# Group-norm statistics setup: where the moments tile is cleared, and the start-up constant and statistics semaphore counts that follow from it

A Trainium2 kernel in raw Bass, reviewed for correctness before it was run.

## The reference

~~~python
import numpy as np
import jax
import jax.numpy as jnp
def _softmax(x, axis=-1):
    return jax.nn.softmax(x, axis=axis)
def _gelu(x):
    return jax.nn.gelu(x, approximate=True)
def _silu(x):
    return jax.nn.silu(x)
def _sigmoid(x):
    return jax.nn.sigmoid(x)
def _layernorm(x, axis=-1, eps=1e-5):
    m = jnp.mean(x, axis=axis, keepdims=True)
    v = jnp.var(x, axis=axis, keepdims=True)
    return (x - m) / jnp.sqrt(v + eps)
def _scatter_add(tgt, idx, src, axis=0):
    return tgt.at[idx].add(src)
def _segment_sum(src, seg, n):
    return jax.ops.segment_sum(src, seg, n)
kernel_name = 'mk_conv_preact_d1_conv_nchw256_efd0a5'
def setup_inputs(seed: int = 0):
    np.random.seed(seed)
    _w = jnp.asarray
    def _rec_inputs():
        import jax
        import jax.numpy as jnp
        _gk = jax.random.key(seed)
        x = -0.0003957 + 1 * jax.random.normal(jax.random.fold_in(_gk, 1), (16, 256, 56, 56), jnp.float32)
        return x
    x = _rec_inputs()
    def _L0_conv_setup():
        import jax, jax.numpy as jnp
        import numpy as np
        OFFSETS8 = ((0, 1), (0, -1), (1, 0), (-1, 0), (1, 1), (1, -1), (-1, 1), (-1, -1))
        DIRS = 8
        key = jax.random.key(seed)
        k1, k2, k3, k4 = jax.random.split(key, 4)
        B, C, H, W = (16, 256, 56, 56)
        x = jax.random.normal(k1, (B, C, H, W), dtype=jnp.float32)
        dw_weight = jax.random.normal(k2, (C, 1, 3, 3), dtype=jnp.float32) * 0.1
        pw_weight = jax.random.normal(k3, (DIRS * C, C), dtype=jnp.float32) * 0.05
        pw_bias = jax.random.normal(k4, (DIRS * C,), dtype=jnp.float32) * 0.01
        return {'x': x, 'dw_weight': dw_weight, 'pw_weight': pw_weight, 'pw_bias': pw_bias}
    _L0_conv_all = _L0_conv_setup()
    _L0_conv_in = {k: v for k, v in _L0_conv_all.items() if k in ('dw_weight', 'pw_weight', 'pw_bias', )}
    del _L0_conv_all
    return {
        "x": x,
        "L0_conv_dw_weight": _L0_conv_in["dw_weight"],
        "L0_conv_pw_weight": _L0_conv_in["pw_weight"],
        "L0_conv_pw_bias": _L0_conv_in["pw_bias"],
    }
def reference(x, L0_conv_dw_weight, L0_conv_pw_weight, L0_conv_pw_bias):
    import jax
    import jax.numpy as jnp
    def _L0_conv_ref(x, dw_weight, pw_weight, pw_bias):
        import jax, jax.numpy as jnp
        import numpy as np
        OFFSETS8 = ((0, 1), (0, -1), (1, 0), (-1, 0), (1, 1), (1, -1), (-1, 1), (-1, -1))
        DIRS = 8
        B, C, H, W = x.shape
        h = jax.lax.conv_general_dilated(x, dw_weight, window_strides=(1, 1), padding=((1, 1), (1, 1)), dimension_numbers=('NCHW', 'OIHW', 'NCHW'), feature_group_count=C)
        h = jax.nn.gelu(h, approximate=False)
        maps = jnp.einsum('bchw,oc->bohw', h, pw_weight) + pw_bias[None, :, None, None]
        maps = maps.reshape(B, DIRS, C, H, W)
        out = jnp.zeros_like(x)
        for i, (dx, dy) in enumerate(OFFSETS8):
            diff = jnp.roll(x, shift=(dy, dx), axis=(-2, -1)) - x
            out = out + maps[:, i] * diff
        return out
    def _gn(v, G=32, eps=1e-5):
        B_, C_, H_, W_ = v.shape
        g = v.reshape(B_, G, C_ // G, H_, W_)
        m = jnp.mean(g, axis=(2, 3, 4), keepdims=True)
        s = jnp.var(g, axis=(2, 3, 4), keepdims=True)
        return ((g - m) / jnp.sqrt(s + eps)).reshape(v.shape)
    def _ln_c(v, eps=1e-6):
        m = jnp.mean(v, axis=1, keepdims=True)
        s = jnp.var(v, axis=1, keepdims=True)
        return (v - m) / jnp.sqrt(s + eps)
    def _ln_t(v, eps=1e-5):
        m = jnp.mean(v, axis=-1, keepdims=True)
        s = jnp.var(v, axis=-1, keepdims=True)
        return (v - m) / jnp.sqrt(s + eps)
    def _to_tokens(v):
        B_, C_, H_, W_ = v.shape
        return v.reshape(B_, C_, H_ * W_).transpose(0, 2, 1)
    def _from_tokens(t, like):
        B_, C_, H_, W_ = like.shape
        return t.transpose(0, 2, 1).reshape(B_, C_, H_, W_)
    x = x + _L0_conv_ref(_gn(x), L0_conv_dw_weight, L0_conv_pw_weight, L0_conv_pw_bias)
    return x
_drawn_inputs = setup_inputs
def setup_inputs(seed=0):
    import zlib
    import numpy as np
    out = dict(_drawn_inputs(seed))
    spreads = {}
    factors = {}
    for name, (base, spread) in spreads.items():
        noise = np.random.default_rng([zlib.crc32(name.encode()), seed]).standard_normal(out[name].shape)
        drawn = base * np.exp(spread * noise) if base else spread * noise
        out[name] = jnp.asarray(drawn.astype(out[name].dtype))
    for name, factor in factors.items():
        out[name] = (out[name] * factor).astype(out[name].dtype)
    return out
~~~

## The kernel before

This version passed the check below.

~~~python
import concourse.bass as bass
from concourse import mybir
from contextlib import ExitStack
def preact_directional_conv(nc, x, pw_t, pw_b, dw, out):
    F32, F32R = mybir.dt.float32, mybir.dt.float32r
    ALU, ACT, AX = mybir.AluOpType, mybir.ActivationFunctionType, mybir.AxisListType
    P = 128
    B, C, H, W = x.shape
    HALVES = C // P
    DIRS = 8
    ROWS = 8
    TILES = H // ROWS
    PX = ROWS * W
    HP, WP = H + 2, W + 2
    TR = ROWS + 2
    PLANE = HP * WP
    GROUP = 8
    EPS = 1e-5
    STEPS = 2 * TILES
    BODIES = B // 2
    BANK = 512
    E3 = (ROWS + 1) * WP
    E1 = ROWS * WP
    PAIRS = ((0, 1, 1, WP), (2, 3, 3, 1), (4, 7, 0, WP + 1), (6, 5, 2, WP - 1))
    NP = len(PAIRS)
    TAPS_PE = ((0, 1, 2, 3), (0, 1, 2, 3))
    TAPS_DVE = tuple(tuple(t for t in range(9) if t not in pe) for pe in TAPS_PE)
    ND = max(len(t) for t in TAPS_PE)
    def taps_before(n, g):
        return n * (len(TAPS_DVE[0]) + len(TAPS_DVE[1])) + sum(len(t) for t in TAPS_DVE[:g])
    PAIRS_BODY = STEPS * HALVES * NP
    GROUPS = [q % 3 for q in range(PAIRS_BODY - 1)] + [1]
    def last_user(q):
        p = q - 1
        while GROUPS[p % PAIRS_BODY] != GROUPS[q]:
            p -= 1
        return p
    x_src = x.rearrange("b (g p) h w -> b g p h w", p=P)
    out_dst = out.rearrange("b (g p) h w -> b p g (h w)", p=P)
    ctx = ExitStack()
    with ctx:
        def sb(name, shape, dt=F32):
            return ctx.enter_context(nc.sbuf_tensor(name, shape, dt))
        def sem(name):
            return ctx.enter_context(nc.semaphore(name))
        def window(base, dims):
            return bass.AP(base.tensor, base.offset, [list(base.ap[0])] + [list(d) for d in dims])
        GUARD = 2
        xpad_t = [sb(f"xpad{i}", [P, GUARD + HALVES * PLANE]) for i in range(2)]
        xpad = [t[:, GUARD:].rearrange("p (g r c) -> p g r c", g=HALVES, c=WP) for t in xpad_t]
        xn = [sb(f"xn{i}", [P, HALVES, TR, WP]) for i in range(2)]
        xhi = [sb(f"xhi{i}", [P, HALVES, TR, WP], F32R) for i in range(2)]
        xlo = [sb(f"xlo{i}", [P, HALVES, TR, WP], F32R) for i in range(2)]
        hid = [sb(f"hid{i}", [P, HALVES, PX]) for i in range(2)]
        hhi = [sb(f"hhi{i}", [P, HALVES, PX], F32R) for i in range(2)]
        hlo = [sb(f"hlo{i}", [P, HALVES, PX], F32R) for i in range(2)]
        ediff = [sb(f"ediff{i}", [P, 3 * E3 + E1]) for i in range(2)]
        acc = [sb(f"acc{i}", [P, 2, PX]) for i in range(2)]
        outb = [sb(f"outb{i}", [P, HALVES, PX]) for i in range(2)]
        w_raw = xpad_t[1][:, 0:HALVES * DIRS * C].rearrange("p (k m) -> p k m", k=HALVES)
        w_hi = sb("w_hi", [P, HALVES, DIRS * C], F32R)
        w_lo = sb("w_lo", [P, HALVES, DIRS * C], F32R)
        dw_f = sb("dw_f", [P, HALVES, 9])
        dw_hi = sb("dw_hi", [P, HALVES, 9], F32R)
        dw_lo = sb("dw_lo", [P, HALVES, 9])
        diag_hi = sb("diag_hi", [P, HALVES, ND, P], F32R)
        diag_lo = sb("diag_lo", [P, HALVES, ND, P], F32R)
        ident = sb("ident", [P, P])
        pb_f = sb("pb_f", [P, HALVES, DIRS])
        zeros = sb("zeros", [P, HALVES, 1, WP])
        neg_half = sb("neg_half", [P, HALVES])
        bn = sb("bn", [P, HALVES, TILES, 6])
        moments = sb("moments", [P, 32])
        mom_t = sb("mom_t", [P, 32])
        sums = sb("sums", [P, 4])
        mean_t = sb("mean_t", [P, 32])
        dev_t = sb("dev_t", [P, 32])
        devs_t = sb("devs_t", [P, 32])
        mean_b = sb("mean_b", [P, 32])
        devs_b = sb("devs_b", [P, 32])
        var_eps = sb("var_eps", [P, HALVES])
        neg_mean = sb("neg_mean", [P, HALVES])
        rstd = [sb(f"rstd{i}", [P, HALVES]) for i in range(2)]
        shift = [sb(f"shift{i}", [P, HALVES]) for i in range(2)]
        bias = [sb(f"bias{i}", [P, HALVES, DIRS]) for i in range(2)]
        psum = ctx.enter_context(nc.psum_tensor("psum", [P, 8, BANK], F32))
        def conv_bank(g):
            return psum[:, g, 0:PX]
        def maps(q):
            b = 2 + 2 * GROUPS[q % PAIRS_BODY]
            return psum[:, b:b + 2, 0:PX]
        weights_in = sem("weights_in")
        x_in = [sem(f"x_in{i}") for i in range(2)]
        out_sent = [sem(f"out_sent{i}") for i in range(2)]
        consts = sem("consts")
        split = sem("split")
        stat = sem("stat")
        scales = sem("scales")
        wraps = sem("wraps")
        xn_s = sem("xn_s")
        xhi_s = sem("xhi_s")
        xlo_s = sem("xlo_s")
        conv_s = sem("conv_s")
        tap_s = sem("tap_s")
        gelu_s = sem("gelu_s")
        hhi_s = sem("hhi_s")
        hlo_s = sem("hlo_s")
        ediff_s = sem("ediff_s")
        maps_s = sem("maps_s")
        biased_s = sem("biased_s")
        prod_s = sem("prod_s")
        acc_s = sem("acc_s")
        fold_s = sem("fold_s")
        final_s = sem("final_s")
        PROD0, ACC0, FINAL0 = NP, NP - 1, HALVES
        STAT = HALVES * TILES + 13
        CONSTS_FIRST, CONSTS = 5, 8
        block = ctx.enter_context(nc.Block())
        def loop(engine, body):
            with engine.Fori(0, BODIES - 1) as i:
                body(i * STEPS, i * 2, False)
            body((BODIES - 1) * STEPS, (BODIES - 1) * 2, True)
        @block.sync
        def _(sp):
            def load_image(b, par):
                for g in range(HALVES):
                    sp.dma_start(xpad[par][:, g, 1:H + 1, 1:W + 1], x_src[b, g]).then_inc(x_in[par], 16)
            load_image(0, 0)
            sp.dma_start(dw_f[:], dw.rearrange("(g p) t -> p g t", p=P)).then_inc(weights_in, 16)
            sp.dma_start(pb_f[:], pw_b).then_inc(weights_in, 16)
            sp.dma_start(w_raw, pw_t.rearrange("(k p) m -> p k m", p=P)).then_inc(weights_in, 16)
            sp.wait_ge(split, 2)
            def body(n0, b0, last):
                for nl in range(STEPS):
                    t, par = nl % TILES, (nl // TILES) % 2
                    if t == 0 and not (last and nl):
                        sp.wait_ge(final_s, n0 * 2 + nl * 2 + FINAL0)
                        load_image(b0 + par + 1, 1 - par)
                    sp.wait_ge(final_s, n0 * 2 + (nl * 2 + 2 + FINAL0))
                    sp.dma_start(out_dst[b0 + par, :, :, t * PX:(t + 1) * PX],
                                 outb[nl % 2][:]).then_inc(out_sent[nl % 2], 16)
            loop(sp, body)
            for par in range(2):
                sp.wait_ge(out_sent[par], 16 * B * TILES // 2)
        @block.gpsimd
        def _(pool):
            nc.gpsimd.memset(ident[:], 0.0).then_inc(consts, 1)
            pool.wait_ge(consts, 1)
            nc.gpsimd.affine_select(out=ident[:], in_=ident[:], compare_op=ALU.not_equal, fill=1.0, base=0,
                                    pattern=[[-1, P]], channel_multiplier=1).then_inc(consts, 1)
            nc.gpsimd.memset(neg_half[:], -0.5).then_inc(consts, 1)
            nc.gpsimd.memset(zeros[:], 0.0).then_inc(consts, 1)
            nc.gpsimd.memset(moments[:], 0.0).then_inc(consts, 1)
            nc.gpsimd.memset(xpad_t[0][:, 0:GUARD], 0.0).then_inc(consts, 1)
            for par in range(2):
                nc.gpsimd.memset(xn[par][:], 0.0).then_inc(consts, 1)
            pool.wait_ge(split, 2)
            nc.gpsimd.memset(xpad_t[1][:, 0:GUARD], 0.0).then_inc(consts, 1)
            pool.sem_inc(final_s, FINAL0)
            def norm_scales(j, par):
                pool.wait_ge(stat, j * STAT + STAT)
                nc.gpsimd.tensor_tensor(rstd[par][:], var_eps[:], neg_half[:], ALU.pow).then_inc(scales, 1)
                pool.wait_ge(scales, j * 3 + 1)
                nc.gpsimd.tensor_tensor(shift[par][:], neg_mean[:], rstd[par][:], ALU.mult).then_inc(scales, 1)
                nc.gpsimd.tensor_tensor(bias[par][:], pb_f[:], window(rstd[par][:], [[1, HALVES], [0, DIRS]]),
                                        ALU.mult).then_inc(scales, 1)
            def split_x(n, nl):
                par = nl % 2
                pool.wait_ge(xhi_s, n + 1)
                nc.gpsimd.tensor_tensor(xlo[par][:], xn[par][:], xhi[par][:].bitcast(F32),
                                        ALU.subtract).then_inc(xlo_s, 1)
            def split_h(n, nl):
                par = nl % 2
                pool.wait_ge(hhi_s, n + 1)
                nc.gpsimd.tensor_tensor(hlo[par][:], hid[par][:], hhi[par][:].bitcast(F32),
                                        ALU.subtract).then_inc(hlo_s, 1)
            def differences(n, nl, b, g):
                t, par = nl % TILES, (nl // TILES) % 2
                top = GUARD + g * PLANE + t * ROWS * WP
                above = xpad_t[par][:, top - 1:top]
                center = xpad_t[par][:, top + WP:top + WP + 1]
                left = xpad_t[par][:, top + WP - 1:top + WP]
                if t == 0 and g == 0:
                    pool.wait_ge(wraps, b * 4 + 4)
                pool.wait_ge(prod_s, n * 2 * NP + (g * NP - NP + PROD0))
                nc.gpsimd.tensor_tensor(
                    window(ediff[g][:, 0:1], [[E3, 3], [1, E3]]), window(above, [[1, 3], [1, E3]]),
                    window(center, [[0, 3], [1, E3]]), ALU.subtract).then_inc(ediff_s, 1)
                nc.gpsimd.tensor_tensor(
                    ediff[g][:, 3 * E3:], window(left, [[1, E1]]), window(center, [[1, E1]]),
                    ALU.subtract).then_inc(ediff_s, 1)
            def finish(n, nl, g):
                t, par = nl % TILES, (nl // TILES) % 2
                if g == 0:
                    pool.wait_ge(out_sent[nl % 2], (n - nl) * 8 + 16 * (nl // 2))
                pool.wait_ge(acc_s, n * 2 * (NP - 1) + (g + 1) * (NP - 1) + ACC0)
                o = outb[nl % 2][:, g, :]
                nc.gpsimd.tensor_tensor(o, acc[g][:, 0, :], acc[g][:, 1, :], ALU.subtract).then_inc(fold_s, 1)
                pool.wait_ge(fold_s, n * 2 + g + 1)
                o = o.rearrange("p (r c) -> p r c", c=W)
                nc.gpsimd.tensor_tensor(o, o, xpad[par][:, g, t * ROWS + 1:(t + 1) * ROWS + 1, 1:W + 1],
                                        ALU.add).then_inc(final_s, 1)
            norm_scales(0, 0)
            split_x(0, 0)
            split_x(1, 1)
            differences(0, 0, 0, 0)
            split_h(0, 0)
            split_x(2, 2)
            def body(n0, b0, last):
                for nl in range(STEPS):
                    t, par, n = nl % TILES, nl // TILES, n0 + nl
                    for g in range(HALVES):
                        if g == 0:
                            differences(n, nl, b0 + par, 1)
                            if not (last and nl + 1 >= STEPS):
                                split_h(n + 1, nl + 1)
                        else:
                            if not (last and nl + 1 >= STEPS):
                                differences(n + 1, nl + 1, b0 + (nl + 1) // TILES, 0)
                            if not (last and nl + 3 >= STEPS):
                                split_x(n + 3, nl + 3)
                            if t == 3 and not (last and par):
                                norm_scales(b0 + par + 1, 1 - par)
                        finish(n, nl, g)
            loop(pool, body)
        @block.scalar
        def _(act):
            def wrap(b, par):
                act.wait_ge(x_in[par], (b - par) * 16 + 32)
                v = xpad[par]
                nc.scalar.copy(v[:, :, 1:H + 1, 0:1], v[:, :, 1:H + 1, W:W + 1]).then_inc(wraps, 1)
                nc.scalar.copy(v[:, :, 1:H + 1, W + 1:WP], v[:, :, 1:H + 1, 1:2]).then_inc(wraps, 1)
                act.wait_ge(wraps, b * 4 + 2)
                nc.scalar.copy(v[:, :, 0:1, :], v[:, :, H:H + 1, :]).then_inc(wraps, 1)
                nc.scalar.copy(v[:, :, H + 1:HP, :], v[:, :, 1:2, :]).then_inc(wraps, 1)
            def normalise(nl, b):
                t, par, ip = nl % TILES, nl % 2, (nl // TILES) % 2
                r0, r1 = (1 if t == 0 else 0), (TR - 1 if t == TILES - 1 else TR)
                if t == 0:
                    nc.scalar.copy(xn[par][:, :, 0:1, :], zeros[:]).then_inc(xn_s, 1)
                    act.wait_ge(scales, b * 3 + 3)
                if t == TILES - 1:
                    nc.scalar.copy(xn[par][:, :, TR - 1:TR, :], zeros[:]).then_inc(xn_s, 1)
                for g in range(HALVES):
                    nc.scalar.activation(
                        xn[par][:, g, r0:r1, 1:W + 1], xpad[ip][:, g, t * ROWS + r0:t * ROWS + r1, 1:W + 1],
                        ACT.Identity, bias=shift[ip][:, g:g + 1], scale=rstd[ip][:, g:g + 1]).then_inc(xn_s, 1)
            def split_x_hi(nl, b):
                t, par = nl % TILES, nl % 2
                act.wait_ge(xn_s, b * (2 * TILES + 2) + (2 * (t + 1) + 1 + (t == TILES - 1)))
                nc.scalar.copy(xhi[par][:], xn[par][:]).then_inc(xhi_s, 1)
            def gelu(n, nl, g):
                act.wait_ge(tap_s, taps_before(n, g + 1))
                nc.scalar.activation(hid[nl % 2][:, g, :], conv_bank(g), ACT.Gelu).then_inc(gelu_s, 1)
            def split_h_hi(n, nl):
                act.wait_ge(gelu_s, n * 2 + 2)
                nc.scalar.copy(hhi[nl % 2][:], hid[nl % 2][:]).then_inc(hhi_s, 1)
            def add_bias(n0, q, k):
                ip, g = (q // (2 * NP * TILES)) % 2, (q // NP) % 2
                for side in range(2):
                    d = PAIRS[k][side]
                    act.wait_ge(maps_s, n0 * (4 * NP) + (2 * q + side + 1))
                    m = maps(q)[:, side, :]
                    nc.scalar.activation(m, m, ACT.Identity, bias=bias[ip][:, g, d:d + 1],
                                         scale=rstd[ip][:, g:g + 1]).then_inc(biased_s, 1)
            wrap(0, 0)
            act.wait_ge(consts, CONSTS)
            normalise(0, 0)
            split_x_hi(0, 0)
            normalise(1, 0)
            split_x_hi(1, 0)
            gelu(0, 0, 0)
            gelu(0, 0, 1)
            split_h_hi(0, 0)
            normalise(2, 0)
            split_x_hi(2, 0)
            gelu(1, 1, 0)
            def body(n0, b0, last):
                for nl in range(STEPS):
                    t, par, n = nl % TILES, nl // TILES, n0 + nl
                    more = lambda k: not (last and nl + k >= STEPS)
                    b3 = b0 + (nl + 3) // TILES
                    q = nl * 2 * NP
                    add_bias(n0, q, 0)
                    if more(1):
                        gelu(n + 1, nl + 1, 1)
                    add_bias(n0, q + 1, 1)
                    if more(1):
                        split_h_hi(n + 1, nl + 1)
                    add_bias(n0, q + 2, 2)
                    if more(3):
                        normalise(nl + 3, b3)
                    add_bias(n0, q + 3, 3)
                    if more(3):
                        split_x_hi(nl + 3, b3)
                    add_bias(n0, q + 4, 0)
                    if more(2):
                        gelu(n + 2, nl + 2, 0)
                    add_bias(n0, q + 5, 1)
                    if t == 2 and not (last and par):
                        wrap(b0 + par + 1, 1 - par)
                    add_bias(n0, q + 6, 2)
                    add_bias(n0, q + 7, 3)
            loop(act, body)
        @block.vector
        def _(dve):
            def image_stats(b, par, first, count):
                for c in range(first, first + count):
                    g, t = divmod(c, TILES)
                    if c == 0:
                        dve.wait_ge(x_in[par], (b - par) * 16 + 32)
                    nc.vector.bn_stats(bn[:, g, t, :], xpad[par][:, g, 1 + t * ROWS:1 + (t + 1) * ROWS, 1:W + 1]
                                       ).then_inc(stat, 1)
            def group_stats(b):
                done = [HALVES * TILES]
                def then(ins):
                    ins.then_inc(stat, 1)
                    done[0] += 1
                def wait():
                    dve.wait_ge(stat, b * STAT + done[0])
                by8 = lambda v: v.rearrange("p (a e) -> p a e", e=GROUP)
                wide = lambda v: window(v, [[1, 32 // GROUP], [0, GROUP]])
                wait()
                for g in range(HALVES):
                    then(nc.vector.bn_aggr(moments[:, 2 * g:2 * g + 2], bn[:, g, :, :].rearrange("p t s -> p (t s)")))
                wait()
                then(nc.vector.transpose(mom_t[:], moments[:]))
                wait()
                then(nc.vector.reduce_sum(sums[:], by8(mom_t[:]), axis=AX.X))
                wait()
                then(nc.vector.tensor_scalar(by8(mean_t[:]), wide(sums[:]), 1.0 / GROUP, None, ALU.mult))
                wait()
                then(nc.vector.tensor_tensor(dev_t[:], mom_t[:], mean_t[:], ALU.subtract))
                wait()
                then(nc.vector.tensor_tensor(dev_t[:], dev_t[:], dev_t[:], ALU.mult))
                wait()
                then(nc.vector.reduce_sum(sums[:], by8(dev_t[:]), axis=AX.X))
                wait()
                then(nc.vector.tensor_scalar(by8(devs_t[:]), wide(sums[:]), 1.0 / GROUP, None, ALU.mult))
                wait()
                then(nc.vector.transpose(mean_b[:], mean_t[:]))
                then(nc.vector.transpose(devs_b[:], devs_t[:]))
                wait()
                then(nc.vector.scalar_tensor_tensor(var_eps[:], mean_b[:, 1:4:2], EPS, devs_b[:, 0:3:2],
                                                    ALU.add, ALU.add))
                then(nc.vector.tensor_scalar(neg_mean[:], mean_b[:, 0:3:2], -1.0, None, ALU.mult))
            def multiply(n0, q, k):
                m, g = q // NP, (q // NP) % 2
                if k == 0:
                    dve.wait_ge(ediff_s, n0 * 4 + (2 * m + 2))
                    dve.wait_ge(final_s, n0 * 2 + (m - 1 + FINAL0))
                dve.wait_ge(biased_s, n0 * (4 * NP) + (2 * q + 2))
                _, _, e, step = PAIRS[k]
                diff = window(ediff[g][:, e * E3 + 1:e * E3 + 2], [[step, 2], [WP, ROWS], [1, W]])
                a = maps(q).rearrange("p s (r c) -> p s r c", c=W)
                to = acc[g][:].rearrange("p s (r c) -> p s r c", c=W) if k == 0 else a
                nc.vector.tensor_tensor(to, a, diff, ALU.mult).then_inc(prod_s, 1)
            def accumulate(n0, q, k):
                m, g = q // NP, (q // NP) % 2
                dve.wait_ge(prod_s, n0 * (2 * NP) + (q + 1 + PROD0))
                if k > 1:
                    dve.wait_ge(acc_s, n0 * 2 * (NP - 1) + (m * (NP - 1) + k - 1 + ACC0))
                nc.vector.tensor_tensor(acc[g][:], maps(q), acc[g][:], ALU.add).then_inc(acc_s, 1)
            def tap(n, nl, g, j):
                if j >= len(TAPS_DVE[g]):
                    return
                ky, kx = divmod(TAPS_DVE[g][j], 3)
                if j == 0:
                    dve.wait_ge(conv_s, n * 2 + (g + 1))
                else:
                    dve.wait_ge(tap_s, taps_before(n, g) + j)
                bank = conv_bank(g).rearrange("p (r c) -> p r c", c=W)
                nc.vector.scalar_tensor_tensor(
                    bank, xn[nl % 2][:, g, ky:ky + ROWS, kx:kx + W], dw_f[:, g, TAPS_DVE[g][j]:TAPS_DVE[g][j] + 1],
                    bank, ALU.mult, ALU.add).then_inc(tap_s, 1)
            dve.wait_ge(consts, CONSTS_FIRST)
            image_stats(0, 0, 0, HALVES * TILES)
            group_stats(0)
            dve.wait_ge(weights_in, 48)
            nc.vector.tensor_copy(w_hi[:], w_raw).then_inc(split, 1)
            dve.wait_ge(split, 1)
            nc.vector.tensor_tensor(w_lo[:], w_raw, w_hi[:].bitcast(F32), ALU.subtract).then_inc(split, 1)
            nc.vector.tensor_copy(dw_hi[:], dw_f[:]).then_inc(split, 1)
            dve.wait_ge(split, 3)
            nc.vector.tensor_tensor(dw_lo[:], dw_f[:], dw_hi[:].bitcast(F32), ALU.subtract).then_inc(split, 1)
            dve.wait_ge(split, 4)
            for g in range(HALVES):
                for j, t in enumerate(TAPS_PE[g]):
                    for diag, w in ((diag_hi, dw_hi[:].bitcast(F32)), (diag_lo, dw_lo[:])):
                        nc.vector.tensor_scalar(diag[:, g, j, :], ident[:], w[:, g, t:t + 1], None,
                                                ALU.mult).then_inc(split, 1)
            dve.sem_inc(prod_s, PROD0)
            dve.sem_inc(acc_s, ACC0)
            for n in range(2):
                for g in range(HALVES):
                    for j in range(9):
                        tap(n, n, g, j)
            MEASURE = {(1, 1): 3, (2, 0): 4, (2, 1): 4, (3, 0): 3}
            def body(n0, b0, last):
                for nl in range(STEPS):
                    t, par, n = nl % TILES, nl // TILES, n0 + nl
                    first = 0
                    for g in range(HALVES):
                        q = (nl * 2 + g) * NP
                        taps = not (last and nl + 2 >= STEPS)
                        def beside(j):
                            if taps:
                                tap(n + 2, nl + 2, g, j)
                        measure = MEASURE.get((t, g), 0) if not (last and par) else 0
                        done = sum(v for k, v in MEASURE.items() if k < (t, g))
                        multiply(n0, q, 0)
                        if measure:
                            image_stats(b0 + par + 1, 1 - par, done, measure)
                        multiply(n0, q + 1, 1)
                        beside(0)
                        accumulate(n0, q + 1, 1)
                        beside(1)
                        multiply(n0, q + 2, 2)
                        beside(2)
                        accumulate(n0, q + 2, 2)
                        beside(3)
                        multiply(n0, q + 3, 3)
                        beside(4)
                        accumulate(n0, q + 3, 3)
                        for j in range(5, 9):
                            beside(j)
                        if (t, g) == (3, 0) and not (last and par):
                            group_stats(b0 + par + 1)
            loop(dve, body)
        @block.tensor
        def _(pe):
            def conv(n, nl, g):
                par, bank = nl % 2, conv_bank(g)
                pe.wait_ge(xhi_s, n + 1)
                if not (isinstance(n, int) and n == 0):
                    pe.wait_ge(gelu_s, n * 2 + (g - 1))
                def products(diag, xs, start, stop):
                    for j, t in enumerate(TAPS_PE[g]):
                        ky, kx = divmod(t, 3)
                        last = nc.tensor.matmul(bank, diag[:, g, j, :], xs[par][:, g, ky:ky + ROWS, kx:kx + W],
                                                start=start and j == 0, stop=stop and j == len(TAPS_PE[g]) - 1)
                    return last
                products(diag_hi, xhi, True, False)
                products(diag_lo, xhi, False, False)
                pe.wait_ge(xlo_s, n + 1)
                products(diag_hi, xlo, False, True).then_inc(conv_s, 1)
            def pointwise(n0, n, nl, q, k):
                par, g = nl % 2, (q // NP) % 2
                p = last_user(q)
                if p % NP == 0:
                    pe.wait_ge(prod_s, n0 * (2 * NP) + (p + 1 + PROD0))
                else:
                    pe.wait_ge(acc_s, n0 * 2 * (NP - 1) + ((p // NP) * (NP - 1) + p % NP + ACC0))
                if g == 0 and k == 0:
                    pe.wait_ge(hhi_s, n + 1)
                for side in range(2):
                    col = PAIRS[k][side] * C + g * P
                    steps = [(w, hhi, kk) for kk in range(HALVES) for w in (w_hi, w_lo)]
                    steps += [(w_hi, hlo, kk) for kk in range(HALVES)]
                    for s, (w, h, kk) in enumerate(steps):
                        if g == 0 and k == 0 and side == 0 and s == 2 * HALVES:
                            pe.wait_ge(hlo_s, n + 1)
                        last = nc.tensor.matmul(maps(q)[:, side, :], w[:, kk, col:col + P], h[par][:, kk, :],
                                                start=s == 0, stop=s == len(steps) - 1)
                    last.then_inc(maps_s, 1)
            pe.wait_ge(split, 4 + 2 * sum(len(t) for t in TAPS_PE))
            for n in range(2):
                for g in range(HALVES):
                    conv(n, n, g)
            def body(n0, b0, last):
                for nl in range(STEPS):
                    n = n0 + nl
                    for g in range(HALVES):
                        q = (nl * 2 + g) * NP
                        pointwise(n0, n, nl, q, 0)
                        if not (last and nl + 2 >= STEPS):
                            conv(n + 2, nl + 2, g)
                        for k in range(1, NP):
                            pointwise(n0, n, nl, q + k, k)
            loop(pe, body)
def kernel(x, L0_conv_dw_weight, L0_conv_pw_weight, L0_conv_pw_bias):
    import numpy as np
    import concourse.bacc as bacc
    from concourse.bass_utils import run_bass_kernel_spmd
    x = np.ascontiguousarray(x)
    arrays = {
        "x": x,
        "pw_t": np.ascontiguousarray(np.asarray(L0_conv_pw_weight).T),
        "pw_b": np.ascontiguousarray(np.asarray(L0_conv_pw_bias).reshape(8, -1, 128).transpose(2, 1, 0)),
        "dw": np.ascontiguousarray(L0_conv_dw_weight).reshape(x.shape[1], 9),
    }
    nc = bacc.Bacc("TRN2", target_bir_lowering=False, num_devices=1)
    args = {k: nc.dram_tensor(k, a.shape, mybir.dt.from_np(a.dtype), kind="ExternalInput").ap()
            for k, a in arrays.items()}
    out = nc.dram_tensor("out", x.shape, mybir.dt.float32, kind="ExternalOutput").ap()
    preact_directional_conv(nc, out=out, **args)
    r = run_bass_kernel_spmd(nc, [arrays], core_ids=[0])
    return r.results[0]["out"]
~~~

## The change

The change lets the vector engine start the first image's statistics as soon as the image has landed, without first waiting for a series of GpSimd memsets. The unused columns of `moments` are now cleared by the vector engine inside `group_stats`, next to the `bn_aggr` calls that fill the other columns. `STAT` grows by one per image and `CONSTS` shrinks by one to match. The vector engine waits for `ident` only just before it builds the diagonal matrices.

~~~diff
--- before.py
+++ after.py
@@ -112,10 +112,10 @@
         acc_s = sem("acc_s")
         fold_s = sem("fold_s")
         final_s = sem("final_s")
         PROD0, ACC0, FINAL0 = NP, NP - 1, HALVES
-        STAT = HALVES * TILES + 13
-        CONSTS_FIRST, CONSTS = 5, 8
+        STAT = HALVES * TILES + 14
+        CONSTS = 7
         block = ctx.enter_context(nc.Block())
         def loop(engine, body):
             with engine.Fori(0, BODIES - 1) as i:
                 body(i * STEPS, i * 2, False)
@@ -149,9 +149,8 @@
             nc.gpsimd.affine_select(out=ident[:], in_=ident[:], compare_op=ALU.not_equal, fill=1.0, base=0,
                                     pattern=[[-1, P]], channel_multiplier=1).then_inc(consts, 1)
             nc.gpsimd.memset(neg_half[:], -0.5).then_inc(consts, 1)
             nc.gpsimd.memset(zeros[:], 0.0).then_inc(consts, 1)
-            nc.gpsimd.memset(moments[:], 0.0).then_inc(consts, 1)
             nc.gpsimd.memset(xpad_t[0][:, 0:GUARD], 0.0).then_inc(consts, 1)
             for par in range(2):
                 nc.gpsimd.memset(xn[par][:], 0.0).then_inc(consts, 1)
             pool.wait_ge(split, 2)
@@ -320,8 +319,9 @@
                     dve.wait_ge(stat, b * STAT + done[0])
                 by8 = lambda v: v.rearrange("p (a e) -> p a e", e=GROUP)
                 wide = lambda v: window(v, [[1, 32 // GROUP], [0, GROUP]])
                 wait()
+                then(nc.vector.memset(moments[:, 2 * HALVES:], 0.0))
                 for g in range(HALVES):
                     then(nc.vector.bn_aggr(moments[:, 2 * g:2 * g + 2], bn[:, g, :, :].rearrange("p t s -> p (t s)")))
                 wait()
                 then(nc.vector.transpose(mom_t[:], moments[:]))
@@ -372,9 +372,8 @@
                 bank = conv_bank(g).rearrange("p (r c) -> p r c", c=W)
                 nc.vector.scalar_tensor_tensor(
                     bank, xn[nl % 2][:, g, ky:ky + ROWS, kx:kx + W], dw_f[:, g, TAPS_DVE[g][j]:TAPS_DVE[g][j] + 1],
                     bank, ALU.mult, ALU.add).then_inc(tap_s, 1)
-            dve.wait_ge(consts, CONSTS_FIRST)
             image_stats(0, 0, 0, HALVES * TILES)
             group_stats(0)
             dve.wait_ge(weights_in, 48)
             nc.vector.tensor_copy(w_hi[:], w_raw).then_inc(split, 1)
@@ -383,8 +382,9 @@
             nc.vector.tensor_copy(dw_hi[:], dw_f[:]).then_inc(split, 1)
             dve.wait_ge(split, 3)
             nc.vector.tensor_tensor(dw_lo[:], dw_f[:], dw_hi[:].bitcast(F32), ALU.subtract).then_inc(split, 1)
             dve.wait_ge(split, 4)
+            dve.wait_ge(consts, 2)
             for g in range(HALVES):
                 for j, t in enumerate(TAPS_PE[g]):
                     for diag, w in ((diag_hi, dw_hi[:].bitcast(F32)), (diag_lo, dw_lo[:])):
                         nc.vector.tensor_scalar(diag[:, g, j, :], ident[:], w[:, g, t:t + 1], None,
~~~

## The check

The check is the build for the chip, then a run in the instruction-level simulator with its race detector on. The run must end, and the outputs must be finite and agree with the reference within bounds. The ways it can end:

A. it passes
B. a data race: two accesses to the same memory (SBUF, PSUM or DRAM) that nothing orders, a PSUM bank conflict among them
C. a semaphore race: a wait that different increments can meet, or an increment or clear that is not ordered with a wait and can change what the wait sees
D. deadlock or hang: instructions wait on each other for ever, whether the build finds the cycle, the simulator stops, or the run times out
E. NaN or inf turns up in an output or on the way
F. wrong values: finite, but they differ from the reference by more than the check allows
G. a read of memory that was never written or still holds another tile's data, or an access out of bounds
H. the build refuses the kernel: no space, an operand or instruction that the hardware rules do not allow, or a check of the builder such as low-precision accumulation
I. the chip stops the program with an error

## The review, before the run

**Counts on `stat`.** `image_stats` gives 14 increments per image (`MEASURE` sums to 3+4+4+3). `group_stats` now gives 1 memset, 2 `bn_aggr`, transpose, reduce, scale, subtract, square, reduce, scale, 2 transposes, `var_eps` and `neg_mean`, which is 14. The total of 28 equals `STAT = HALVES * TILES + 14`. The `wait()` after `bn_aggr` asks for 17, which covers the memset. `norm_scales` waits for `j * STAT + STAT`. Safe.

**`moments`.** The memset covers columns 4 to 31 and `bn_aggr` covers 0 to 3, so the transpose reads 32 written columns. For the next image, the memset overwrites bytes that the old transpose read. That transpose was waited on through `stat` in the previous call. Safe.

**Counts on `consts`.** The order is now ident 1, affine_select 2, neg_half 3, zeros 4, guard0 5, xn0 6, xn1 7, then guard1 8 after `split`. ACT's `CONSTS = 7` still covers `zeros` and both `xn` tiles. `dve.wait_ge(consts, 2)` covers the finished `ident` before `diag_hi` and `diag_lo` read it. Only Pool increments this semaphore, in order. Safe.

**What the removed `dve.wait_ge(consts, CONSTS_FIRST)` also ordered.** It stood before every `stat` and `split` increment, so any engine waiting on those inherited "the first five Pool memsets are complete". The readers of those memsets are:

- `zeros` and the `xn` borders: ACT has its own wait on 7. DVE and Pool reach `xn` through `xhi_s` or `conv_s`, which follow it. Safe.
- The guard of `xpad_t[0]`: Pool reads it in `differences(0, 0, 0, 0)`, after `split_x(0, 0)` waited on `xhi_s`, which follows ACT's wait on 7. Safe.
- The guard of `xpad_t[1]`: read much later, after Pool waited on its own later `scales` increments. Unchanged.
- `ident`: the new wait on 2. Safe.
- `neg_half`: written by `nc.gpsimd.memset(neg_half[:], -0.5).then_inc(consts, 1)` as increment 3. It is read by Pool in `nc.gpsimd.tensor_tensor(rstd[par][:], var_eps[:], neg_half[:], ALU.pow)`.

**The least trusted place is that last pair.** Before the first `pow`, Pool executes three waits: `consts >= 1`, `split >= 2` and `stat >= 28`. The first proves only the ident memset.

In the old version `stat >= 27` implied DVE had seen `consts >= 5`, so the path memset → consts → DVE → stat → Pool existed. Now DVE reaches both `split` 2 and `stat` 28 having waited only on `x_in`, `weights_in` and its own semaphores. Its first `consts` wait comes after `dve.wait_ge(split, 4)`. No semaphore path therefore runs from the `neg_half` memset to the first `pow`.

Only program order on Pool remains. The kernel does not rely on that elsewhere: it waits on `consts` 1 between memset and `affine_select` of `ident`, on `scales` between `rstd` and `shift`, and on `fold_s` between the fold and the final add. All three are same-engine, same-partition dependencies. The Trainium skill's GPSIMD Engine Reference also says completion gates only what waits on the semaphore and does not hold back the next Pool instruction.

In time the memset finishes long before the image has landed, so the values would be right. A detector that works on ordering would still report a write and a read of `neg_half` with nothing between them. Later `pow` calls are ordered by `scales`.

**Other.** The SBUF footprint is unchanged. The memset is a plain fp32 SBUF write. `w_raw` reuse still waits on `split` 2. PSUM use is untouched. No new wait cycle appears, because DVE now waits for less and later.

The remaining doubt is whether the detector accepts Pool program order across the five intervening memsets.

A 0.28, B 0.65, C 0.02, D 0.01, E 0.01, F 0.01, G 0.01, H 0.01, I 0.00

Forecast: B.

## The result

The version failed with a data race.

~~~text
RaceCondition: Single-core race (core 0)
READ(neg_half) without proper synchronization with prior op WRITE(neg_half) which is Pool instruction #8, but this READ is only synchronized with Pool instructions through #5.
Prior Instruction I-247 :  PL Memset out=[dt.float32@neg_half_set:[[2, 128], [1, 2]]] mode=Const constant=3204448256  update:S[consts]++1
Current Instruction I-256 :  PL TensorTensor wait:S[stat]>=28 out=[dt.float32@rstd0_set:[[2, 128], [1, 2]]] in=[dt.float32@var_eps_set:[[2, 128], [1, 2]], dt.float32@neg_half_set:[[2, 128], [1, 2]]] op=AluOpType.pow  update:S[scales]++1
~~~

## The repair

A later version passed the same check. Against the failing version:

~~~diff
--- before.py
+++ after.py
@@ -90,10 +90,12 @@
             b = 2 + 2 * GROUPS[q % PAIRS_BODY]
             return psum[:, b:b + 2, 0:PX]
         weights_in = sem("weights_in")
+        small_in = sem("small_in")
         x_in = [sem(f"x_in{i}") for i in range(2)]
         out_sent = [sem(f"out_sent{i}") for i in range(2)]
         consts = sem("consts")
         split = sem("split")
+        taps_split = sem("taps_split")
         stat = sem("stat")
         scales = sem("scales")
         wraps = sem("wraps")
@@ -126,8 +128,8 @@
                 for g in range(HALVES):
                     sp.dma_start(xpad[par][:, g, 1:H + 1, 1:W + 1], x_src[b, g]).then_inc(x_in[par], 16)
             load_image(0, 0)
-            sp.dma_start(dw_f[:], dw.rearrange("(g p) t -> p g t", p=P)).then_inc(weights_in, 16)
-            sp.dma_start(pb_f[:], pw_b).then_inc(weights_in, 16)
+            sp.dma_start(dw_f[:], dw.rearrange("(g p) t -> p g t", p=P)).then_inc(small_in, 16)
+            sp.dma_start(pb_f[:], pw_b).then_inc(small_in, 16)
             sp.dma_start(w_raw, pw_t.rearrange("(k p) m -> p k m", p=P)).then_inc(weights_in, 16)
             sp.wait_ge(split, 2)
             def body(n0, b0, last):
@@ -153,8 +155,6 @@
             nc.gpsimd.memset(xpad_t[0][:, 0:GUARD], 0.0).then_inc(consts, 1)
             for par in range(2):
                 nc.gpsimd.memset(xn[par][:], 0.0).then_inc(consts, 1)
-            pool.wait_ge(split, 2)
-            nc.gpsimd.memset(xpad_t[1][:, 0:GUARD], 0.0).then_inc(consts, 1)
             pool.sem_inc(final_s, FINAL0)
             def norm_scales(j, par):
                 pool.wait_ge(stat, j * STAT + STAT)
@@ -199,10 +199,15 @@
                 o = o.rearrange("p (r c) -> p r c", c=W)
                 nc.gpsimd.tensor_tensor(o, o, xpad[par][:, g, t * ROWS + 1:(t + 1) * ROWS + 1, 1:W + 1],
                                         ALU.add).then_inc(final_s, 1)
+            pool.wait_ge(consts, CONSTS)
+            pool.wait_ge(small_in, 32)
             norm_scales(0, 0)
             split_x(0, 0)
             split_x(1, 1)
             differences(0, 0, 0, 0)
+            pool.wait_ge(split, 2)
+            nc.gpsimd.memset(xpad_t[1][:, 0:GUARD], 0.0).then_inc(consts, 1)
+            pool.wait_ge(consts, CONSTS + 1)
             split_h(0, 0)
             split_x(2, 2)
             def body(n0, b0, last):
@@ -375,20 +380,21 @@
                     bank, ALU.mult, ALU.add).then_inc(tap_s, 1)
             image_stats(0, 0, 0, HALVES * TILES)
             group_stats(0)
-            dve.wait_ge(weights_in, 48)
-            nc.vector.tensor_copy(w_hi[:], w_raw).then_inc(split, 1)
-            dve.wait_ge(split, 1)
-            nc.vector.tensor_tensor(w_lo[:], w_raw, w_hi[:].bitcast(F32), ALU.subtract).then_inc(split, 1)
-            nc.vector.tensor_copy(dw_hi[:], dw_f[:]).then_inc(split, 1)
-            dve.wait_ge(split, 3)
-            nc.vector.tensor_tensor(dw_lo[:], dw_f[:], dw_hi[:].bitcast(F32), ALU.subtract).then_inc(split, 1)
-            dve.wait_ge(split, 4)
+            dve.wait_ge(small_in, 32)
+            nc.vector.tensor_copy(dw_hi[:], dw_f[:]).then_inc(taps_split, 1)
+            dve.wait_ge(taps_split, 1)
+            nc.vector.tensor_tensor(dw_lo[:], dw_f[:], dw_hi[:].bitcast(F32), ALU.subtract).then_inc(taps_split, 1)
+            dve.wait_ge(taps_split, 2)
             dve.wait_ge(consts, 2)
             for g in range(HALVES):
                 for j, t in enumerate(TAPS_PE[g]):
                     for diag, w in ((diag_hi, dw_hi[:].bitcast(F32)), (diag_lo, dw_lo[:])):
                         nc.vector.tensor_scalar(diag[:, g, j, :], ident[:], w[:, g, t:t + 1], None,
-                                                ALU.mult).then_inc(split, 1)
+                                                ALU.mult).then_inc(taps_split, 1)
+            dve.wait_ge(weights_in, 16)
+            nc.vector.tensor_copy(w_hi[:], w_raw).then_inc(split, 1)
+            dve.wait_ge(split, 1)
+            nc.vector.tensor_tensor(w_lo[:], w_raw, w_hi[:].bitcast(F32), ALU.subtract).then_inc(split, 1)
             dve.sem_inc(prod_s, PROD0)
             dve.sem_inc(acc_s, ACC0)
             for n in range(2):
@@ -463,10 +469,11 @@
                         last = nc.tensor.matmul(maps(q)[:, side, :], w[:, kk, col:col + P], h[par][:, kk, :],
                                                 start=s == 0, stop=s == len(steps) - 1)
                     last.then_inc(maps_s, 1)
-            pe.wait_ge(split, 4 + 2 * sum(len(t) for t in TAPS_PE))
+            pe.wait_ge(taps_split, 2 + 2 * sum(len(t) for t in TAPS_PE))
             for n in range(2):
                 for g in range(HALVES):
                     conv(n, n, g)
+            pe.wait_ge(split, 2)
             def body(n0, b0, last):
                 for nl in range(STEPS):
                     n = n0 + nl
~~~

## Which parts matter

Each of these was run through the same check:

- only the part of the repair at lines 93 to 93 (from `x_in = [sem(f"x_in{i}") for i in range(2)]`) of the failing version: failed with a data race, as before
- only the part of the repair at lines 206 to 206 (from `split_h(0, 0)`) of the failing version: failed with a data race, as before
- the repair without its part at lines 156 to 202 (from `pool.wait_ge(split, 2)`) of the failing version: failed with a data race, as before
- the repair without its part at lines 206 to 206 (from `split_h(0, 0)`) of the failing version: passed the check
- the repair without its part at lines 378 to 391 (from `dve.wait_ge(weights_in, 48)`) of the failing version: deadlocked ("DeadlockException: Deadlock detected! / simulate(): machine quiescent with 17 timeline(s) still parked — deadlock: /   core 0 I-1149: parked on SemWait { wait: SyncWait { sync_type: semaphore, id: 116, ant_name: Some("tap_s"), wait_mode: sem_ge_imm, wait_value: Some(5), wait_reg: None }, receive_overhead_ns: 8 }")
- the repair without its part at lines 466 to 470 (from `pe.wait_ge(split, 4 + 2 * sum(len(t) for t in TAPS_PE))`) of the failing version: deadlocked ("DeadlockException: Deadlock detected! / simulate(): machine quiescent with 26 timeline(s) still parked — deadlock: /   core 0 I-10001: parked on SemWait { wait: SyncWait { sync_type: semaphore, id: 126, ant_name: Some("final_s"), wait_mode: sem_ge_reg, wait_value: None, wait_reg: Some("SP_tmp_84") }, receive_overhead_ns: 0 }")

## Why

**The fault.** Pool writes `neg_half` with `nc.gpsimd.memset(neg_half[:], -0.5).then_inc(consts, 1)`, the third increment of `consts`. Pool reads it in the first `norm_scales(0, 0)`, as the exponent of `nc.gpsimd.tensor_tensor(rstd[par][:], var_eps[:], neg_half[:], ALU.pow)`. Both run on the same engine, and no semaphore path joins them.

Before that read Pool performs three waits. `pool.wait_ge(consts, 1)` covers only the `ident` memset. `pool.wait_ge(split, 2)` and `pool.wait_ge(stat, j * STAT + STAT)`, with a value of 28, cover what the vector engine knew when it made those increments.

In the earlier version the vector engine began with `dve.wait_ge(consts, CONSTS_FIRST)`, a wait for 5. Every later `stat` increment therefore carried "consts has reached 5" back to Pool, and the third increment was included. That wait looked as though it existed only for the vector engine's reads of `ident` and its use of `moments`, but it also ordered Pool's own read.

The change deleted it. On the way to `stat` 28 the vector engine now waits only on `x_in` and on its own `stat`. On the way to `split` 2 it adds only `weights_in` and its own `split`. The new `dve.wait_ge(consts, 2)` stands after `dve.wait_ge(split, 4)`, too late to pass anything back, and 2 would not cover the third increment in any case.

The message agrees: the write is Pool instruction #8, and the read, shown with `wait:S[stat]>=28`, is synchronised only through #5. The runs do not show which printed instruction is #5, but the `ident` memset behind the `consts` wait of 1 fits.

**What removes it.** The repair's part at lines 156 to 202 puts `pool.wait_ge(consts, CONSTS)` before `norm_scales(0, 0)`. That wait for 7 includes the third increment. The repair without this part failed with a data race as before, so the part is necessary to this repair. The wait is a real ordering of the read after the write, not a silencing of the check. The same part adds `pool.wait_ge(small_in, 32)`, which `pb_f` needs once the `split` wait no longer precedes `norm_scales`.

**What has nothing to do with it.**
- The new semaphores `small_in` and `taps_split` belong to a reordering of start-up that lets the taps go ahead of the big weight split. The declaration of `small_in` alone left the race.
- The part at line 206 puts the `split` wait and the guard memset of `xpad_t[1]`, which the part at lines 156 to 202 takes out, back at a later place. Alone it left the race, and the repair without it passed.
- The parts at lines 378 to 391 and 466 to 470 are needed only for agreement inside that reordering. Without the first, the vector engine stands at `dve.wait_ge(weights_in, 48)`, a semaphore that now reaches only 16. Its `tap` calls come later in its code, so a `gelu` waiting for `tap_s` 5 never proceeds. Without the second, PE waits for `split` 20, and `split` now stops at 2. Its convolutions and pointwise products come after that wait, so `final_s` does not advance past its initial 2 and SP parks on it.

**Smallest repair.** One line in the failing version, `pool.wait_ge(consts, 3)` before `norm_scales(0, 0)`, should suffice (not run). It leaves the earlier vector start intact.

**Not settled.** The part at lines 156 to 202 was not run alone, and the `consts` wait was not separated from the lines beside it. No run shows whether a wait for 3 would do as well as 7.

## On a chip

Harm on a chip is unlikely, though no chip run is shown. By the code, the read also waits for a whole image to load and for 28 vector instructions, and the two accesses cover the same partitions. The Trainium skill's GPSIMD Engine Reference describes stale reads when a different core wrote the partitions, and says each core starts the next instruction as soon as it finishes its own share, so the checker's objection is to an ordering left to program order and time.

## The review in hindsight

The forecast was right, and so was the cause. The deciding step was to ask what the deleted wait had also ordered ("What the removed `dve.wait_ge(consts, CONSTS_FIRST)` also ordered"), list the readers of Pool's start-up writes, and then list Pool's own waits before the first `pow`: `consts` 1, `split` 2 and `stat` 28. Tracing each to what the vector engine had seen left `neg_half` uncovered, and the message names exactly that pair.

It also read the kernel's habit correctly: waits between dependent Pool instructions elsewhere showed that program order was not being relied on.

One small slip did not affect the result. "The first five Pool memsets are complete" is not what the old wait meant: its five increments were four memsets and the `affine_select`. The guard of `xpad_t[0]` and the `xn` tiles came after the fifth increment, so the old wait never covered them, although the list presents their readers as readers of those memsets.

## What to carry to other kernels

When a wait is deleted or moved later, list everything it ordered, including what other engines inherited through the semaphores raised after it. An engine can depend on such a path even for its own earlier write: in the earlier version Pool's first read of a Pool constant was ordered by semaphores only through a round trip through the vector engine. The race detector did not accept program order on Pool as ordering, so check, for each engine that reads a constant, that a wait covering the write comes before its first read, the writing engine included.
